# A change to a kernel

A Trainium2 kernel in raw Bass. Each change is traced through the code before it is run; then its result is given, and at the end why.

## The inputs

From the reference program:

~~~python
kernel_name = 'mk_vit_tower_postln_d1_tok_img768_r4_7d75a7'
~~~

The reference program's inputs, by name, type and shape:

~~~text
x: float32 [64, 3, 224, 224]
L0_tok_cls_token: float32 [1, 1, 192]
L0_tok_W: float32 [192, 6912]
L0_tok_b: float32 [192]
L0_attn_W_attn: float32 [192, 576]
L0_attn_b_attn: float32 [576]
L0_attn_W_proj: float32 [192, 192]
L0_attn_b_proj: float32 [192]
L0_ffn_ln1_g: float32 [192]
L0_ffn_ln1_b: float32 [192]
L0_ffn_qkv_w: float32 [576, 192]
L0_ffn_proj_w: float32 [192, 192]
L0_ffn_proj_b: float32 [192]
L0_ffn_ln2_g: float32 [192]
L0_ffn_ln2_b: float32 [192]
L0_ffn_gate_w: float32 [8, 192]
L0_ffn_gate_b: float32 [8]
L0_ffn_w1: float32 [8, 768, 192]
L0_ffn_b1: float32 [8, 768]
L0_ffn_w2: float32 [8, 192, 768]
L0_ffn_b2: float32 [8, 192]
~~~

## The kernel

This version passes the check below. Parts that the changes do not touch are left out, as marked.

~~~python
from contextlib import ExitStack
import numpy as np
import concourse.bass as bass
from concourse import mybir
F32 = mybir.dt.float32
I32 = mybir.dt.int32
ALU = mybir.AluOpType
ACT = mybir.ActivationFunctionType
AX_X = mybir.AxisListType.X
P = 128
BATCH, CHANNELS, SIDE = 64, 3, 224
IMGS = BATCH * CHANNELS
HALF = SIDE // 2
CROP = 192
FREQ = CROP // 2 + 1
PAIR = 2 * FREQ
BINS = 16
BIN = CROP * CROP // BINS
CHUNKS = BIN // P
DIM = 192
SEQ = BINS + 1
ROWS = FREQ * PAIR
EPS = 1e-5
TOKENS = BATCH * SEQ
TG_IMGS = 6
TG = TG_IMGS * SEQ
TGROUPS = -(-BATCH // TG_IMGS)
HEADS, HEAD = 12, 16
SLOT = 32
KH = DIM // 2
# ... lines 31 to 36 stand in the diff
NC = TT // 3
MT = TOKENS * TOPK // P + EXPERTS - 1
SHARE_T = TT - 1
TAIL = TOKENS - SHARE_T * P
def constants():
    y = np.arange(HALF)[:, None] + 0.5
    k = np.arange(FREQ)[None, :]
    angle = 2.0 * np.pi * ((2 * y * k) % (2 * SIDE)) / (2 * SIDE)
    dft = np.concatenate([np.cos(angle), np.sin(angle)], 1).astype(np.float32)
    gy, gx = np.meshgrid(np.arange(CROP), np.arange(CROP), indexing="ij")
    dist = np.sqrt((gx - CROP / 2.0) ** 2 + (gy - CROP / 2.0) ** 2).reshape(-1)
    order = np.argsort(dist, kind="stable")
    ky, kx = (gy - CROP // 2).reshape(-1)[order], (gx - CROP // 2).reshape(-1)[order]
    sign = (ky * kx < 0).astype(np.int64)
    row = (np.abs(kx) * 2 + sign) * FREQ + np.abs(ky)
    rank_row = np.ascontiguousarray(row.reshape(BINS * CHUNKS, P).T.astype(np.int32))
    pos = np.arange(SEQ)[:, None].astype(np.float32)
    div = np.exp(np.arange(0, DIM, 2).astype(np.float32) * (-np.log(10000.0) / DIM))
    pe = np.zeros((SEQ, DIM), np.float32)
    pe[:, 0::2] = np.sin(pos * div)
    pe[:, 1::2] = np.cos(pos * div)
    tok = np.arange(TG)
    own = tok[:, None] // SEQ == tok[None, :] // SEQ
    causal = own & (tok[:, None] >= tok[None, :])
    masks = np.stack([np.where(m, 0.0, -1e30) for m in (causal, own)], 1).astype(np.float32)
    n = np.arange(P)
    e = np.arange(EXPERTS)
    return {"dft": dft, "rank_row": rank_row, "masks": masks, "identity": np.eye(P, dtype=np.float32),
            "ring_pos": pe[1:].reshape(BINS // 2, 2, 1, DIM).repeat(BATCH, 2).transpose(1, 2, 0, 3).reshape(
                P, BINS // 2, DIM),
            "cls_pos": pe[None, 0],
            "own": (np.arange(KH)[:, None] // HEAD == np.arange(HPH)).astype(np.float32),
            "before": (n[:, None] < n[None, :]).astype(np.float32), "all_ones": np.ones((P, P), np.float32),
            "iota": np.tile(np.arange(MT, dtype=np.float32), (P, 1)),
            "multiples": np.tile(P * np.arange(TT, dtype=np.float32), (P, 1)),
            "not_past": np.tile((e[None, :] <= e[:, None]).astype(np.float32), (P, 1, 1))}
def at_least(eng, sem, n):
    if not (isinstance(n, int) and n <= 0):
        eng.wait_ge(sem, n)
# ... lines 76 to 100 left out
def spectrum(nc, ctx, sem, xh, table, dft_in):
    sb = lambda name, shape, dt=F32: ctx.enter_context(nc.sbuf_tensor(name, shape, dt))
    R = sb("power", [FREQ, PAIR, R_GROUPS * G_IMGS])
# ... lines 104 to 128 left out
    def program_sync(sp):
        sp.dma_start(dft[:, :], dft_in).then_inc(dft_in_s, 16)
        sp.sem_inc(root_room, R_GROUPS)
        def load(g, j):
            at_least(sp, fold_done, g - Y_RING + 1)
            at_least(sp, odd_fold, g - Y_RING + 1)
            sp.dma_start(img[:, j % Y_RING, :, :].rearrange("p h n -> p h n"),
                         xh[:, :, bass.ds(g * G_IMGS * SIDE, G_IMGS * SIDE)].rearrange("h p n -> p h n")
                         ).then_inc(img_in[j % Y_RING], 16)
        def part_of(p, lo, n, rows):
            images = slice(G_IMGS * ([0] + PASS_ENDS)[p], G_IMGS * PASS_ENDS[p])
            offset = R_GROUPS * G_IMGS if p == PASSES - 1 else 0
            held = slice(images.start - offset, images.stop - offset)
            dst = table.rearrange("(l r) i -> l r i", l=FREQ)[:, :, images]
            sp.dma_start(dst[rows, bass.ds(lo, n)], R[:, :, held][rows, bass.ds(lo, n)]).then_inc(stored[p], 16)
        all_but_one, last_row = slice(0, FREQ - 1), slice(FREQ - 1, FREQ)
# ... lines 145 to 169 left out
    def program_pool(pool):
        def fold_group(g, j):
            pool.wait_ge(img_in[j % Y_RING], g // Y_RING * 16 + 16)
            at_least(pool, dft1_done, (g - FOLD_RING + 1) * UPG)
            pool.tensor_tensor(fold[:, j % FOLD_RING, 0], img[:, j % Y_RING, 0], img[:, j % Y_RING, 1], ALU.add
                               ).then_inc(fold_done, 1)
        def sum_group(g, j):
            pool.wait_ge(sq_done, UPG * (g + 1))
            at_least(pool, root_done, g - SS_RING + 1)
# ... lines 179 to 189 left out
    def program_tensor(pe):
        pe.wait_ge(dft_in_s, 16)
        def first_dft(u, j):
# ... lines 193 to 195 left out
            at_least(pe, folded_done, u - 1)
            for i in range(2):
                for chunk in range(2):
                    for part in range(2):
                        x0 = ((j % UPG) * 2 + i) * SIDE + chunk * HALF
                        col = chunk * PAIR + part * FREQ
                        last = pe.matmul(ps1[0:HALF, j % 2, i, col:col + FREQ],
                                         fold[:, j // UPG % FOLD_RING, part, x0:x0 + HALF],
                                         dft[:, part * FREQ:(part + 1) * FREQ], start=True, stop=True)
            last.then_inc(dft1_done, 1)
        def second_dft(u, j):
            pe.wait_ge(folded_done, u + 1)
            at_least(pe, uv_done, u - 1)
# ... lines 209 to 211 left out
            for part in range(2):
                last = pe.matmul(out[:, :, part * FREQ:(part + 1) * FREQ], dft[:, FREQ:PAIR],
                                 src[:, 1, :, (1 - part) * FREQ:(2 - part) * FREQ], start=True, stop=True)
# ... lines 215 to 221 left out
    def program_scalar(act):
        def far_copy(u, j):
            act.wait_ge(dft1_done, u + 1)
            at_least(act, folded_done, u - 1)
            act.activation(far[:, j % 2], ps1[0:HALF, j % 2, :, PAIR:2 * PAIR], ACT.Copy).then_inc(far_done, 1)
        def odd_copy(u, j):
            act.wait_ge(dft2_done, u + 1)
            at_least(act, uv_done, u - 1)
# ... lines 230 to 236 left out
        def root(g, j):
# ... lines 238 to 240 left out
            out = R[:, :, bass.ds(col, G_IMGS)].rearrange("p (s k) i -> p s i k", s=2)
# ... lines 242 to 256 left out
    def program_vector(dve):
        def fold_columns(u, j):
            dve.wait_ge(far_done, u + 1)
            at_least(dve, dft2_done, u - A_RING + 1)
            near = ps1[0:HALF, j % 2, :, 0:PAIR]
            for part, op in ((0, ALU.add), (1, ALU.subtract)):
                last = dve.tensor_tensor(folded[:, j % A_RING, part], near, far[:, j % 2], op)
            last.then_inc(folded_done, 1)
        def fold_odd(g, j):
            dve.wait_ge(img_in[j % Y_RING], g // Y_RING * 16 + 16)
            at_least(dve, dft1_done, (g - FOLD_RING + 1) * UPG)
            dve.tensor_tensor(fold[:, j % FOLD_RING, 1], img[:, j % Y_RING, 0], img[:, j % Y_RING, 1], ALU.subtract
                              ).then_inc(odd_fold, 1)
        def combine(u, j):
            dve.wait_ge(odd_done, u + 1)
            if j % UPG == 0:
                at_least(dve, ss_done, u - (UV_RING - 1) * UPG)
            even = ps2[0:FREQ, j % 2, 0, 0:2 * PAIR].rearrange("p (i c) -> p i c", i=2)
            i0 = (j % UPG) * 2
            for part, op in ((0, ALU.subtract), (1, ALU.add)):
                last = dve.tensor_tensor(uv[:, j // UPG % UV_RING, part, i0:i0 + 2, :], even, odd[:, j % 2], op)
# ... lines 278 to 289 left out
def tokens_of_rings(nc, ctx, sem, rank_row, index_in, a, table, raw, W, xT, qk, spectrum_done):
    ps = W["psum"]
    sb = lambda name, shape, dt=F32: ctx.enter_context(nc.sbuf_tensor(name, shape, dt))
# ... lines 293 to 305 left out
    adds_in, adds_set, cls_set, cls_stored, gate = (
# ... lines 307 to 311 left out
    def program_sync(sp):
        spectrum_done(sp)
        def load_index(q, j):
            at_least(sp, rows_used, (q - 1) * CHUNKS)
            sp.dma_start(rank_row[:, j % 2, :], a["rank_row"][:, bass.ds(q * 2 * CHUNKS, 2 * CHUNKS)]
# ... lines 317 to 326 left out
        def store(q, j):
            sp.wait_ge(tok_out, q + 1)
            for half in range(2):
                sp.dma_start(raw.rearrange("(b s) e -> b s e", s=SEQ)[:, bass.ds(2 * q + half + 1, 1), :],
# ... lines 331 to 341 left out
    def program_pool(pool):
        spectrum_done(pool)
        def step(n, j):
            at_least(pool, rows_used, n - RING + 1)
# ... lines 346 to 348 left out
            pool.sem_inc(gate, 1)
            for half in range(2):
                pool.indirect_dma_start(
                    out=rows[:, j % RING, half, :], out_offset=None, in_=table,
                    in_offset=bass.IndirectOffsetOnAxis(
# ... lines 354 to 356 left out
    def by_position(buf, first, count):
        return buf[0:KH, :, 0:TOKENS].rearrange("p h (b s) -> p h s b", s=SEQ)[:, :, bass.ds(first, count), :]
    def program_tensor(pe):
        pe.wait_ge(wt_in, 16 * CHANNELS)
        def turn(b, j):
# ... lines 362 to 369 left out
            for h in range(2):
                last = pe.transpose(ps[0:KH, 2, h * P:h * P + rows_of], source[:, h * KH:(h + 1) * KH],
                                    W["identity"][0:rows_of, 0:rows_of])
            last.then_inc(turned, 1)
        def project(b, j):
            pe.wait_ge(batch_set, b + 1)
            at_least(pe, qk_out, b)
# ... lines 377 to 382 left out
        def step(n, j):
# ... lines 384 to 389 left out
            if chunk == 0:
                at_least(pe, tok_out, (n - CHUNKS) // CHUNKS)
# ... lines 392 to 401 left out
    def program_scalar(act):
        act.wait_ge(W["in"], W["in_n"])
        def batch(b, j):
# ... lines 405 to 408 left out
            part = ps[0:KH, 2, 0:2 * P].rearrange("p (h n) -> p h n", h=2)[:, :, 0:n]
            act.activation(by_position(xT, first, count), part.rearrange("p h (s b) -> p h s b", b=BATCH), ACT.Copy)
            at_least(act, batch_mm, b - 1)
            act.activation(batchT[:, j % 2, :, 0:n], part, ACT.Copy).then_inc(batch_set, 1)
            act.wait_ge(batch_mm, b + 1)
            for t in range(4):
                last = act.activation(by_position(qk, first, count)[:, t], ps[0:KH, 3, t * P:t * P + n].rearrange(
                    "p (s b) -> p s b", b=BATCH), ACT.Identity, bias=W["bqk"][:, t:t + 1])
            last.then_inc(qk_out, 1)
        pipeline(act, batch, 2, [(2, PAIRS, 2)], PAIRS + 1)
    def program_vector(dve):
# ... lines 420 to 425 left out
        def step(q, j):
            dve.wait_ge(rows_used, (q + 1) * CHUNKS)
            at_least(dve, tok_stored[j % 2], q // 2 * 32)
            if not isinstance(q, int) or q >= 2:
                dve.wait_ge(turned, q)
            dve.tensor_tensor(tok[:, j % 2, None, :], ps[:, j % 2, None, 0:DIM], ring_pos[:, bass.ds(q, 1), :], ALU.add
# ... lines 432 to 472 left out
        last = dve.bn_stats(st[:, t, :], x[:, t, :])
# ... lines 474 to 476 left out
        last = dve.bn_aggr(mv[:, t, :], st[:, t, :])
# ... lines 478 to 481 left out
        last = dve.tensor_scalar(out[:, t, :], x[:, t, :], mv[:, t, 0:1], mv[:, t, 1:2], ALU.subtract, ALU.mult)
    last.then_inc(sem, 1)
def attention(sem, name, W, B, layer, raw, x_all, ready):
    S = lambda n: sem(f"{name}_{n}")
    psum = W["psum"]
# ... lines 487 to 493 left out
    scores_psum = psum[0:TG, 0:4, 0:HEADS // 4 * TG]
    probs_psum = psum[0:TG, 4:7, 0:HEADS // 3 * TG]
# ... lines 496 to 522 left out
    def program_sync(sp):
        if not L1:
            ready(sp)
            for c in range(NC):
                full = min((c + 1) * 3, TOKENS // P)
                sp.dma_start(x_all[:, c * 3:full, :],
                             raw[c * TC:full * P, :].rearrange("(t p) e -> p t e", p=P)).then_inc(raw_in[c], 16)
            sp.dma_start(x_all[0:TAIL, TT - 1, :], raw[SHARE_T * P:TOKENS, :]).then_inc(raw_in[NC - 1], 16)
    def program_pool(pool):
# ... lines 532 to 542 left out
        for c in range(NC if L1 else NC + 1):
# ... lines 544 to 549 left out
            if L1:
                pool.wait_ge(z_done, 3 * (c + 1))
                part = slice(c * 3, c * 3 + 3)
                pool.tensor_tensor(x_all[:, part, :], z[:, part, :], x_all[:, part, :], ALU.add).then_inc(twice, 1)
    def program_tensor(pe):
        pe.wait_ge(W["in"], W["in_n"])
        def x_transposes(c):
            pe.wait_ge(xin_done, c + 1)
            at_least(pe, xT_done, 2 * c)
            for h in range(2):
                for i in range(3):
                    last = pe.transpose(psum[0:KH, h, i * P:(i + 1) * P], xin[:, c * 3 + i, h * KH:(h + 1) * KH],
                                        W["identity"])
            last.then_inc(x_tr, 1)
        def projections(c):
            pe.wait_ge(xT_done, 2 * (c + 1))
            for t in range(4):
                n = c * 4 + t
                at_least(pe, qk_done, n - QK_BANKS + 1)
                for h in range(2):
                    last = pe.matmul(psum[0:KH, 2 + n % QK_BANKS, 0:TC], W["wqk"][:, h, t * KH:(t + 1) * KH],
                                     xT[0:KH, h, c * TC:(c + 1) * TC], start=(h == 0), stop=(h == 1))
                last.then_inc(qk_mm, 1)
        def project_v(g):
            at_least(pe, v_done, g - 1)
            for h in range(2):
                last = pe.matmul(psum[0:TG, 6 + g % 2, 0:DIM], xT[0:KH, h, g * TG:(g + 1) * TG],
# ... lines 577 to 589 left out
        def scores(g):
            pe.wait_ge(k_ready, g + 1)
            at_least(pe, masked, g)
# ... lines 593 to 597 left out
        def p_transposes(g):
# ... lines 599 to 602 left out
            at_least(pe, pT_done, g)
            for n in range(HEADS):
                last = pe.transpose(probs_psum[:, n // 4, n % 4 * TG:(n % 4 + 1) * TG], s[:, g % 4, n, :],
                                    W["identity"][0:TG, 0:TG])
            last.then_inc(p_tr, 1)
        def values(g):
            pe.wait_ge(pT_done, g + 1)
            at_least(pe, oT_done, g)
            for n in range(HEADS):
                slot = n % HPH // 2
                last = pe.matmul(psum[slot * SLOT:(slot + 1) * SLOT, 7, n // HPH * TG:(n // HPH + 1) * TG],
                                 v[:, g, n, :], pT[:, g % 2, n, :], start=(n % 2 == 0), stop=(n % 2 == 1))
            last.then_inc(av, 1)
        def out_projection(t):
# ... lines 617 to 620 left out
            at_least(pe, z_done, t - 1)
            for h in range(2):
                last = pe.matmul(psum[:, t % 2, 0:DIM], xT[0:KH + h, h, t * P:(t + 1) * P],
                                 W["wp"][0:KH + h, h, :], start=(h == 0), stop=(h == 1))
            last.then_inc(proj, 1)
        def t_transposes(c):
            pe.wait_ge(normed, c + 1)
            at_least(pe, tT_done, 2 * c)
            for h in range(2):
                for i in range(3):
                    last = pe.transpose(psum[0:KH, 4 + h, i * P:(i + 1) * P],
                                        W["normed"][:, c * 3 + i, h * KH:(h + 1) * KH], W["identity"])
            last.then_inc(t_tr, 1)
        def router_logits(c):
            pe.wait_ge(tT_done, 2 * (c + 1))
            for t in range(c * 3, c * 3 + 3):
                for h in range(2):
                    last = pe.matmul(psum[:, 2, t * EXPERTS:(t + 1) * EXPERTS], W["tT"][:, h, t * P:(t + 1) * P],
                                     W["gate"][:, h, :], start=(h == 0), stop=(h == 1))
# ... lines 640 to 647 left out
    def program_scalar(act):
        act.wait_ge(W["in"], W["in_n"])
        def copy_xT(c):
            act.wait_ge(x_tr, c + 1)
            for h in range(2):
                act.activation(xT[0:KH, h, c * TC:(c + 1) * TC], psum[0:KH, h, 0:TC], ACT.Identity,
                               scale=W["g1"][:, h:h + 1], bias=W["b1"][:, h:h + 1]).then_inc(xT_done, 1)
        def copy_qk(c):
            for t in range(4):
                n = c * 4 + t
                act.wait_ge(qk_mm, n + 1)
                act.activation(qk[:, t, c * TC:(c + 1) * TC], psum[0:KH, 2 + n % QK_BANKS, 0:TC], ACT.Copy
                               ).then_inc(qk_done, 1)
        def own_rows(g):
            at_least(act, sc_mm, g - 1)
            for n in range(HPH):
                last = act.activation(k_own[:, g % 2, :, n, :], qk[:, 2:4, g * TG:(g + 1) * TG], ACT.Identity,
                                      scale=W["own"][:, n:n + 1])
# ... lines 666 to 682 left out
        def exponent(g):
            act.wait_ge(less, g + 1)
            act.activation(s[:, g % 4], s[:, g % 4], ACT.Exp, scale=SCALE).then_inc(exped, 1)
        def copy_pT(g):
            act.wait_ge(p_tr, g + 1)
            at_least(act, av, g - 1)
            act.activation(pT[:, g % 2].rearrange("p (b h) t -> p b (h t)", b=3), probs_psum, ACT.Copy
                           ).then_inc(pT_done, 1)
        def copy_oT(g):
            act.wait_ge(av, g + 1)
            act.activation(xT[0:KH, :, g * TG:(g + 1) * TG], psum[0:KH, 7, 0:2 * TG].rearrange("p (h t) -> p h t", h=2),
                           ACT.Copy).then_inc(oT_done, 1)
        by_groups([(3, exponent), (0, later_own_rows), (5, copy_pT), (6, copy_oT)])
        if L1:
            for c in range(NC):
                act.wait_ge(t_tr, c + 1)
                for h in range(2):
                    act.activation(W["tT"][:, h, c * TC:(c + 1) * TC], psum[0:KH, 4 + h, 0:TC], ACT.Identity,
                                   scale=W["g2"][:, h:h + 1], bias=W["b2"][:, h:h + 1]).then_inc(tT_done, 1)
    def program_vector(dve):
        dve.wait_ge(W["in"], W["in_n"])
        for g in range(G):
            dve.wait_ge(v_mm, g + 1)
            for odd in range(2):
                out = v[:, g, :, odd * HEAD:(odd + 1) * HEAD].rearrange("p (n o) d -> p n o d", o=2)[:, :, odd, :]
                part = psum[0:TG, 6 + g % 2, 0:DIM].rearrange("p (n o d) -> p n o d", o=2, d=HEAD)[:, :, odd, :]
                if L1:
                    last = dve.tensor_copy(out, part)
                else:
                    bias = W["bv"].rearrange("p (n o d) -> p n o d", o=2, d=HEAD)[:, :, odd, :]
                    last = dve.tensor_tensor(out, part, bias, ALU.add)
            last.then_inc(v_done, 1)
        def mask_and_max(g):
            dve.wait_ge(sc_mm, g + 1)
            at_least(dve, p_tr, g - 3)
# ... lines 718 to 722 left out
            at_least(dve, less, g - 3)
            dve.tensor_reduce(mx[:, g % 4, :], s[:, g % 4], AX_X, ALU.max).then_inc(maxed, 1)
        def sums(g):
            dve.wait_ge(exped, g + 1)
            at_least(dve, shared_out, g - 3)
            dve.tensor_reduce(rs[:, g % 4, :], s[:, g % 4], AX_X, ALU.add).then_inc(summed, 1)
            dve.wait_ge(summed, 2 * g + 1)
            dve.reciprocal(rs[:, g % 4, :], rs[:, g % 4, :]).then_inc(summed, 1)
        by_groups([(2, mask_and_max), (3, sums)])
        for c in range(NC + 1 if L1 else NC + 2):
            if c < NC:
                if not L1:
                    dve.wait_ge(raw_in[c], 32 if c == NC - 1 else 16)
                for t in range(c * 3, c * 3 + 3):
                    dve.wait_ge(proj, t + 1)
                    dve.tensor_tensor(z[:, t, :], psum[:, t % 2, 0:DIM], x_all[:, t, :], ALU.add
                                      ).then_inc(z_done, 1)
                dve.wait_ge(z_done, 3 * (c + 1))
                statistics(dve, c, z, st, mv, stat1)
            if 1 <= c <= NC:
                normalise(dve, c - 1, z, mv, W["normed"] if L1 else x_all, pow1, normed)
                if not L1:
                    dve.wait_ge(normed, c)
                    statistics(dve, c - 1, x_all, B["st_next"], B["mv_next"], stat0)
            if not L1 and c >= 2:
                normalise(dve, c - 2, x_all, B["mv_next"], W["normed"], pow0, xin_done)
        dve.wait_ge(normed, NC)
    def done(eng):
        eng.wait_ge(normed, NC)
        if L1:
            eng.wait_ge(tT_done, 2 * NC)
            eng.wait_ge(twice, NC)
    return program_sync, program_pool, program_tensor, program_scalar, program_vector, done
def experts(nc, ctx, sem, W, x_all, xs, ys, out, attention_done):
    sb = lambda n, shape, dt=F32: ctx.enter_context(nc.sbuf_tensor(f"moe_{n}", shape, dt))
# ... lines 758 to 766 stand in the diff
    logits = sb("logits", [P, TT, EXPERTS])
    top = sb("top", [P, TT, 8])
    topi = sb("topi", [P, TT, 8], mybir.dt.uint32)
    topf = sb("topf", [P, TT, TOPK])
    e21 = sb("e21", [P, TT])
    den = sb("den", [P, TT])
    share = sb("share", [P, TT, TOPK])
    pick = sb("pick", [P, TOPK, TT, EXPERTS])
    cw = sb("cw", [P, TT, EXPERTS])
    cwT = sb("cwT", [EXPERTS, TPAD])
    both = sb("both", [P, TT + 1, EXPERTS])
    count = sb("count", [P, EXPERTS])
    over = sb("over", [P, EXPERTS, TT])
    tiles = sb("tiles", [P, EXPERTS])
    upto = sb("upto", [P, EXPERTS, EXPERTS])
    end = sb("end", [P, EXPERTS])
    start = sb("start", [P, EXPERTS])
    place = sb("place", [P, TT, EXPERTS])
    picked = sb("picked", [P, TOPK, TT, EXPERTS])
    slot_f = sb("slot_f", [P, TOPK, TT])
    slot = sb("slot", [P, TOPK, TT], I32)
    past = sb("past", [1, MT, EXPERTS])
    tile_f = sb("tile_f", [1, MT])
    tile_expert = sb("tile_expert", [1, MT], I32)
    st = sb("st", [P, TT, 6])
    mv = sb("mv", [P, TT, 2])
    psum = W["psum"]
    w2_in, route_mm, route, e_done, counted, slot_done = (
        S("w2_in"), S("route_mm"), S("route"), S("e_done"), S("counted"), S("slot"))
    sent, row_in, x_tr, rowT_done, w1_set, h_mm, g_done, y_mm, y_done = (
        S("sent"), [S(f"row_in{i}") for i in range(4)], S("x_tr"), S("rowT"), S("w1_set"), S("h_mm"), S("g_done"),
        S("y_mm"), S("y"))
    y_stored = [S(f"y_stored{i}") for i in range(4)]
    gathered = [S(f"gathered{t}") for t in range(TT)]
    cw_set, cw_tr, cwT_done, b2_mm, biased = S("cw_set"), S("cw_tr"), S("cwT"), S("b2_mm"), S("biased")
    rows_set, summed, stat, powed, final, out_done = (
        S("rows_set"), S("summed"), S("stat"), S("pow"), S("final"), S("out"))
    U = 4
    ROUTE_MARKS = 16
    HALVES = 2
    def tile_rows(t):
        return P if t < SHARE_T else TAIL
    def by_tiles(eng, parts):
        lags = max(lag for lag, _ in parts)
        def step(n, j):
            for lag, f in parts:
                if not isinstance(n, int) or lag <= n < MT + lag:
                    f(n - lag, (j - lag) % U)
        first = 2 * U
        pipeline(eng, step, first, [(first, MT, U)], MT + lags)
    def expert_of(i, engine):
        return nc.values_load(tile_expert[0:1, bass.ds(i, 1)], engines=[engine], min_val=0, max_val=EXPERTS - 1,
                              skip_runtime_bounds_check_because="the table is clamped to the last expert")
    def program_sync(sp):
        attention_done(sp)
        for e in range(0, EXPERTS, 2):
            sp.dma_start(w2[:, e:e + 2], W["w2"][e * HT:(e + 2) * HT].rearrange("(e m) p n -> p e m n", m=HT)
                         ).then_inc(w2_in, 16)
# ... lines 825 to 831 stand in the diff
        by_tiles(sp, [(0, load), (3, store)])
        flat = out.rearrange("b s e -> (b s) e")
        for c in range(NC):
            sp.wait_ge(final, c + 1)
            full = min((c + 1) * 3, SHARE_T)
            sp.dma_start(flat[c * TC:full * P, :].rearrange("(t p) e -> p t e", p=P), normed[:, c * 3:full, :]
                         ).then_inc(out_done, 16)
        sp.dma_start(flat[SHARE_T * P:TOKENS, :], normed[0:TAIL, SHARE_T, :]).then_inc(out_done, 16)
        sp.wait_ge(out_done, 16 * (NC + 1))
    def program_pool(pool):
        pool.wait_ge(W["xs_set"], 16)
        pool.wait_ge(slot_done, 1)
        for t in range(TT):
            for k in range(TOPK):
                n = tile_rows(t)
                pool.indirect_dma_start(out=xs, out_offset=bass.IndirectOffsetOnAxis(ap=slot[0:n, k, t, None], axis=0),
                                        in_=normed[0:n, t, :], in_offset=None).then_inc(sent, 16)
        for j in range(4):
            pool.wait_ge(y_stored[j], 16 * (MT // 4))
        pool.wait_ge(rows_set, 1)
        for t in range(TT):
            for k in range(TOPK):
                n = tile_rows(t)
                pool.indirect_dma_start(out=back[0:n, t, k, :], out_offset=None, in_=ys,
                                        in_offset=bass.IndirectOffsetOnAxis(ap=slot[0:n, k, t, None], axis=0)
                                        ).then_inc(gathered[t], 16)
        for c in range(NC):
            pool.wait_ge(stat, 2 * (c + 1))
            inverse_root(pool, W, mv[:, c * 3:c * 3 + 3, 1:2], powed, 2 * c)
    def program_tensor(pe):
        attention_done(pe)
        pe.wait_ge(W["in"], W["in_n"])
        pe.wait_ge(counted, 1)
        pe.matmul(psum[:, 1, 0:(TT + 1) * EXPERTS], W["before"], both[:, :, :].rearrange("p t e -> p (t e)"),
                  start=True, stop=False)
        for ahead in range(TT):
            later = TT - ahead
            last = pe.matmul(psum[:, 1, (ahead + 1) * EXPERTS:(TT + 1) * EXPERTS].rearrange("p (t e) -> p t e", t=later),
                             W["all_ones"], both[:, ahead, None, :].to_broadcast([P, later, EXPERTS]),
                             start=False, stop=(ahead == TT - 1))
        last.then_inc(route_mm, 1)
        pe.wait_ge(cw_set, 1)
        for t in range(TT):
            last = pe.transpose(psum[0:EXPERTS, 3 + t // 4, t % 4 * P:(t % 4 + 1) * P], cw[:, t, :], W["identity"])
        last.then_inc(cw_tr, 1)
        for t in range(TT):
            if t == 0:
                pe.wait_ge(cwT_done, 3)
            at_least(pe, biased, t - 1)
            pe.matmul(psum[:, 6 + t % 2, 0:DIM], cwT[:, t * P:(t + 1) * P], W["b2"], start=True, stop=True
                      ).then_inc(b2_mm, 1)
        pe.wait_ge(biased, TT)
        pe.wait_ge(w2_in, 16 * EXPERTS // 2)
# ... lines 885 to 905 stand in the diff
            pe.wait_ge(g_done, 2 * (i + 1))
            at_least(pe, y_done, i - 1)
            for m in range(HT):
                last = pe.matmul(psum[:, 6 + j % 2, 0:DIM], hT[:, j % 2, m * P:(m + 1) * P],
                                 w2[:, bass.ds(e, 1), m, :].rearrange("p a n -> p (a n)"),
                                 start=(m == 0), stop=(m == HT - 1))
            last.then_inc(y_mm, 1)
        by_tiles(pe, [(0, row_transposes), (1, hidden), (2, results)])
    def program_scalar(act):
        act.wait_ge(route, 3)
        act.activation(e21[:, :], e21[:, :], ACT.Exp).then_inc(e_done, 1)
        act.wait_ge(cw_tr, 1)
        for b in range(3):
            n = min(4, TT - 4 * b) * P
            act.activation(cwT[:, b * 4 * P:b * 4 * P + n], psum[0:EXPERTS, 3 + b, 0:n], ACT.Copy).then_inc(cwT_done, 1)
        def copy_rowT(i, j):
# ... lines 922 to 940 stand in the diff
        dve.wait_ge(W["logits_mm"], NC)
        c.did(dve.tensor_tensor(logits[:, :, :], psum[:, 2, 0:TT * EXPERTS].rearrange("p (t e) -> p t e", t=TT),
                                W["gate_b"][:, None, :].to_broadcast([P, TT, EXPERTS]), ALU.add))
        c.wait()
        for t in range(TT):
            last = dve.max(top[:, t, :], logits[:, t, :])
        c.did(last)
        c.wait()
        c.did(dve.tensor_tensor(e21[:, :], top[:, :, 1], top[:, :, 0], ALU.subtract))
        for t in range(TT):
            last = dve.max_index(topi[:, t, :], top[:, t, :], logits[:, t, :])
        c.did(last)
        c.wait()
        c.did(dve.tensor_copy(topf[:, :, :], topi[:, :, 0:TOPK]))
        c.wait()
        for k in range(TOPK):
            last = dve.tensor_tensor(pick[:, k], W["iota"][:, None, 0:EXPERTS].to_broadcast([P, TT, EXPERTS]),
                                     topf[:, :, k, None].to_broadcast([P, TT, EXPERTS]), ALU.is_equal)
        c.did(last)
        c.wait()
        c.did(dve.tensor_tensor(both[:, 0:TT, :], pick[:, 0], pick[:, 1], ALU.add))
        c.wait()
        dve.memset(both[:, TT, :], 0.0)
        dve.memset(both[TAIL:P, SHARE_T, :], 0.0).then_inc(counted, 1)
        dve.wait_ge(e_done, 1)
        c.did(dve.tensor_scalar(den[:, :], e21[:, :], 1.0, None, ALU.add))
        c.wait()
        c.did(dve.reciprocal(share[:, :, 0], den[:, :]))
        c.wait()
        c.did(dve.tensor_tensor(share[:, :, 1], e21[:, :], share[:, :, 0], ALU.mult))
        dve.wait_ge(route_mm, 1)
        c.did(dve.tensor_copy(count[:, :], psum[:, 1, TT * EXPERTS:(TT + 1) * EXPERTS]))
        c.wait()
        c.did(dve.tensor_tensor(over[:, :, :], count[:, :, None].to_broadcast([P, EXPERTS, TT]),
# ... lines 975 to 978 left out
        c.did(dve.tensor_tensor(upto[:, :, :], tiles[:, None, :].to_broadcast([P, EXPERTS, EXPERTS]), W["not_past"],
                                ALU.mult))
        c.wait()
        c.did(dve.tensor_reduce(end[:, :], upto[:, :, :], AX_X, ALU.add))
        c.wait()
        dve.tensor_tensor(start[:, :], end[:, :], tiles[:, :], ALU.subtract).then_inc(sh, 1)
        dve.tensor_tensor(past[:, :, :], end[0:1, None, :].to_broadcast([1, MT, EXPERTS]),
                          W["iota"][0:1, 0:MT, None].to_broadcast([1, MT, EXPERTS]), ALU.is_le).then_inc(sh, 1)
        dve.wait_ge(sh, 2)
        dve.tensor_reduce(tile_f[:, :], past[:, :, :], AX_X, ALU.add).then_inc(sh, 1)
        dve.scalar_tensor_tensor(out=place[:, :, :], in0=start[:, None, :].to_broadcast([P, TT, EXPERTS]),
                                 scalar=float(P), in1=psum[:, 1, 0:TT * EXPERTS].rearrange("p (t e) -> p t e", t=TT),
                                 op0=ALU.mult, op1=ALU.add).then_inc(sh, 1)
        dve.wait_ge(sh, 4)
        dve.tensor_scalar(tile_f[:, :], tile_f[:, :], float(EXPERTS - 1), None, ALU.min).then_inc(sh, 1)
        for k in range(TOPK):
            dve.tensor_tensor(picked[:, k], pick[:, k], place[:, :, :], ALU.mult).then_inc(sh, 1)
        dve.wait_ge(sh, 5 + TOPK)
        dve.tensor_reduce(slot_f[:, :, :], picked[:, :, :, :], AX_X, ALU.add).then_inc(sh, 1)
        dve.wait_ge(sh, 6 + TOPK)
        c.did(dve.tensor_copy(slot[:, :, :], slot_f[:, :, :]))
        c.wait()
        dve.sem_inc(slot_done, 1)
        dve.tensor_copy(tile_expert[:, :], tile_f[:, :]).then_inc(slot_done, 1)
        c.end()
        for k in range(TOPK):
            dve.tensor_tensor(picked[:, k], pick[:, k], share[:, :, k, None].to_broadcast([P, TT, EXPERTS]),
                              ALU.mult).then_inc(sh, 1)
        dve.wait_ge(sh, 6 + 2 * TOPK)
        dve.tensor_tensor(cw[:, :, :], picked[:, 0], picked[:, 1], ALU.add).then_inc(cw_set, 1)
        for t in range(TT):
            dve.wait_ge(b2_mm, t + 1)
            dve.tensor_tensor(x_all[:, t, :], psum[:, 6 + t % 2, 0:DIM], x_all[:, t, :], ALU.add).then_inc(biased, 1)
        dve.wait_ge(slot_done, 2)
# ... lines 1013 to 1019 stand in the diff
            dve.tensor_copy(y[:, j, :], psum[:, 6 + j % 2, 0:DIM]).then_inc(y_done, 1)
        by_tiles(dve, [(0, place_w1), (2, copy_y)])
        for c in range(NC + 1):
            if c < NC:
                for t in range(c * 3, c * 3 + 3):
                    dve.wait_ge(gathered[t], 16 * TOPK)
                    for k in range(TOPK):
                        dve.scalar_tensor_tensor(out=x_all[:, t, :], in0=back[:, t, k, :], scalar=share[:, t, k:k + 1],
                                                 in1=x_all[:, t, :], op0=ALU.mult, op1=ALU.add).then_inc(summed, 1)
                        dve.wait_ge(summed, t * TOPK + k + 1)
                statistics(dve, c, x_all, st, mv, stat)
            if c >= 1:
                normalise(dve, c - 1, x_all, mv, normed, powed, final)
    sh = S("sh")
    return program_sync, program_pool, program_tensor, program_scalar, program_vector
# ... lines 1035 to 1041 stand in the diff
    raw = dram("ring_tokens", TOKENS, DIM)
    xs = dram("expert_inputs", MT * P, DIM)
    ys = dram("expert_outputs", MT * P, DIM)
    with ExitStack() as ctx:
        sem = lambda name: ctx.enter_context(nc.semaphore(name))
        rank_row = ctx.enter_context(nc.sbuf_tensor("rank_row", [P, 2, 2 * CHUNKS], I32))
        index_in = [sem(f"index_in{i}") for i in range(2)]
        with ExitStack() as first:
            *spec, stored, root_done = spectrum(nc, first, sem, a["x"], table, a["dft"])
        def spectrum_done(eng):
            eng.wait_ge(root_done, GROUPS)
            for s in stored[:-1]:
                eng.wait_ge(s, STORES)
            eng.wait_ge(stored[-1], 32)
        sb = lambda n, shape, dt=F32: ctx.enter_context(nc.sbuf_tensor(n, shape, dt))
        psum = ctx.enter_context(nc.psum_tensor("psum", [P, 8, 512], F32))
        minus_half = sb("minus_half", [P, 1])
        zeros = sb("zeros", [P, DIM])
        x_all = sb("x_all", [P, TT, DIM])
        half_set, ones_set, zeros_set, pad_set, v_pad_set, loaded, xs_set = (
            sem("half_set"), sem("ones_set"), sem("zeros_set"), sem("pad_set"), sem("v_pad_set"), sem("loaded"), sem("xs_set"))
        shared = {"psum": psum, "minus_half": minus_half[:, :], "half_set": half_set, "ones_set": ones_set,
                  "pad_set": pad_set, "v_pad_set": v_pad_set, "in": loaded,
                  "tT": sb("tT", [KH, 2, TPAD]), "normed": sb("normed", [P, TT, DIM]), "z": sb("z", [P, TT, DIM])}
        xT, qk = sb("xT", [KH + 1, 2, TPAD]), sb("qk", [KH, 4, TPAD])
        shared.update(xT=xT, qk=qk, qk_out=sem("qk_out"))
        loads = []
        def constant(name, shape, *, source=None, broadcast=False):
            buf = sb(f"c_{name}", shape)
            src = a[source or name]
            loads.append((buf[:], src.to_broadcast(shape) if broadcast else src))
            return buf[:]
        for name, shape in (("identity", [P, P]), ("own", [KH, HPH]), ("before", [P, P]), ("all_ones", [P, P]),
                            ("iota", [P, MT]), ("multiples", [P, TT]), ("not_past", [P, EXPERTS, EXPERTS])):
            shared[name] = constant(name, shape)
        masks = constant("masks", [TG, 2, TG])
        layers = []
        for l in range(2):
            w = dict(shared, mask=masks[:, l, :])
            for n, rows, cols in (("wqk", KH, 2 * DIM), ("wv", KH, DIM), ("wp", KH + 1, DIM)):
                w[n] = sb(f"c_{n}{l}", [rows, 2, cols])[:]
                loads.append((w[n][0:KH], a[f"{n}{l}"].rearrange("(h p) e -> p h e", h=2)))
            loads.append((w["wp"][KH:KH + 1, 1, :], a[f"bp{l}"]))
            layers.append(w)
        layers[0]["bqk"] = constant("bqk0", [KH, 4])
        layers[0]["bv"] = constant("bv0", [TG, DIM], broadcast=True)
        for key, name in (("g1", "g1"), ("b1", "be1"), ("g2", "g2"), ("b2", "be2")):
# ... lines 1089 to 1104 stand in the diff
        with ExitStack() as second:
            rings = tokens_of_rings(nc, second, sem, rank_row, index_in, a, table, raw, layers[0], xT, qk, spectrum_done)
        rings_done, rings_in = rings[-2:]
        with ExitStack() as third:
            bufs = attention_buffers(lambda n, shape: third.enter_context(nc.sbuf_tensor(n, shape, F32)))
        att0 = attention(sem, "a0", layers[0], bufs, 0, raw, x_all, rings_done)
        att1 = attention(sem, "a1", layers[1], bufs, 1, raw, x_all, att0[-1])
        moe_p = experts(nc, ctx, sem, moe, x_all, xs, ys, out, att1[-1])
        block = ctx.enter_context(nc.Block())
        @block.sync
        def _(sp):
            for q in range(2):
                sp.dma_start(rank_row[:, q, :], a["rank_row"][:, q * 2 * CHUNKS:(q + 1) * 2 * CHUNKS]
                             ).then_inc(index_in[q], 16)
            spec[0](sp)
            rings[0](sp)
            att0[0](sp)
            moe_p[0](sp)
        @block.gpsimd
        def _(pool):
            spec[1](pool)
            rings[1](pool)
            rings_done(pool)
            att0[1](pool)
            att0[-1](pool)
            att1[1](pool)
            moe_p[1](pool)
        @block.tensor
        def _(pe):
            spec[2](pe)
            spectrum_done(pe)
            rings[2](pe)
            att0[2](pe)
            att0[-1](pe)
            att1[2](pe)
            moe_p[2](pe)
        @block.scalar
        def _(act):
            spec[3](act)
            spectrum_done(act)
            act.wait_ge(rings_in, 16 * CHANNELS)
            for dst, src in loads:
                act.dma_start(dst, src).then_inc(loaded, 16)
            act.wait_ge(zeros_set, 1)
            act.dma_start(xs.rearrange("(t p) e -> p t e", p=P), zeros[:, None, :].to_broadcast([P, MT, DIM])
                          ).then_inc(xs_set, 16)
            rings[3](act)
            rings_done(act)
            att0[3](act)
            att0[-1](act)
            att1[3](act)
            moe_p[3](act)
        @block.vector
        def _(dve):
            spec[4](dve)
            spectrum_done(dve)
# ... lines 1161 to 1167 stand in the diff
            rings[4](dve)
            rings_done(dve)
            dve.memset(bufs["v"][:], 0.0).then_inc(v_pad_set, 1)
            dve.wait_ge(v_pad_set, 1)
            att0[4](dve)
            att0[-1](dve)
            att1[4](dve)
            moe_p[4](dve)
def kernel(**inputs):
    import concourse.bacc as _bacc
    from concourse.bass_utils import run_bass_kernel_spmd as _run
    i = {n: np.asarray(v) for n, v in inputs.items()}
    x = np.roll(i["x"], (BATCH // 2, CHANNELS // 2), axis=(0, 1))
# ... lines 1181 to 1186 stand in the diff
        cls=i["L0_tok_cls_token"].reshape(1, DIM), w_tok=i["L0_tok_W"].T, b_tok=i["L0_tok_b"][None],
        wqk0=wa[:, :2 * DIM], wv0=wa[:, 2 * DIM:], bqk0=ba[:2 * DIM].reshape(4, KH).T, bv0=ba[None, 2 * DIM:],
        wp0=i["L0_attn_W_proj"], bp0=i["L0_attn_b_proj"][None],
        wqk1=wf[:, :2 * DIM], wv1=wf[:, 2 * DIM:], wp1=i["L0_ffn_proj_w"].T, bp1=i["L0_ffn_proj_b"][None],
# ... lines 1191 to 1198 stand in the diff
    for n in INPUTS:
        v = np.ascontiguousarray(arrays[n])
        feed[f"in_{n}"] = v
        aps[n] = nc.dram_tensor(f"in_{n}", v.shape, mybir.dt.from_np(v.dtype), kind="ExternalInput").ap()
    out = nc.dram_tensor("out_0", (BATCH, SEQ, DIM), F32, kind="ExternalOutput").ap()
    build(nc, aps, out)
    return _run(nc, [feed], core_ids=[0]).results[0]["out_0"]
~~~

## The check

Each version is built for the chip and then run in the instruction-level simulator with its race detector on. The run must end, and the outputs must be finite and agree with the reference within bounds. A version can fail by a data race, a semaphore race, a deadlock, NaN or inf, wrong values, a read of memory that it has not written, or a refusal by the build. The simulator fills memory that was never written with NaN and refuses most reads of bytes that still belong to an earlier tile.

## Change 1, to the kernel above

~~~diff
--- before.py
+++ after.py
@@ -31,6 +31,8 @@
 SCALE = HEAD ** -0.5
 EXPERTS, HIDDEN, TOPK = 8, 768, 2
 HT = HIDDEN // P
+REST = DIM - P
+W1_COLS = HIDDEN + HIDDEN // 2 + HT
 TT = -(-TOKENS // P)
 TPAD = TT * P
 TC = 3 * P
@@ -758,9 +760,9 @@
     S = lambda n: sem(f"moe_{n}")
     w1, normed = W["w1_buf"], W["normed"]
     w2 = sb("w2", [P, EXPERTS, HT, DIM])
-    rowin = sb("rowin", [P, 4, DIM])
-    rowT = sb("rowT", [KH + 1, 2, 2, P])
-    w1_now = sb("w1_now", [KH + 1, 2, 2, HIDDEN])
+    rowin = sb("rowin", [P, 4, 2 * P])
+    rowT = sb("rowT", [P, 2, 2, P])
+    w1_now = sb("w1_now", [P, 2, W1_COLS])
     hT = sb("hT", [P, 2, HIDDEN])
     y = sb("y", [P, 4, DIM])
     back = sb("back", [P, TT, TOPK, DIM])
@@ -825,7 +827,8 @@
         sp.wait_ge(sent, 16 * TOPK * TT)
         def load(i, j):
             at_least(sp, x_tr, i - 3)
-            sp.dma_start(rowin[:, j, :], xs[bass.ds(i * P, P), :]).then_inc(row_in[j], 16)
+            sp.dma_start(rowin[:, j, 0:DIM], xs[bass.ds(i * P, P), :]).then_inc(row_in[j], 16)
+            sp.dma_start(rowin[:, j, DIM:2 * P], xs[bass.ds(i * P, P), P:DIM]).then_inc(row_in[j], 16)
         def store(i, j):
             sp.wait_ge(y_done, i + 1)
             sp.dma_start(ys[bass.ds(i * P, P), :], y[:, j, :]).then_inc(y_stored[j], 16)
@@ -885,21 +888,24 @@
         pe.wait_ge(slot_done, 2)
         pe.wait_ge(rows_set, 1)
         def row_transposes(i, j):
-            pe.wait_ge(row_in[j], i // 4 * 16 + 16)
+            pe.wait_ge(row_in[j], i // 4 * 32 + 32)
             at_least(pe, rowT_done, 2 * i)
-            for k in range(2):
-                last = pe.transpose(psum[0:KH, 0, k * P:(k + 1) * P], rowin[:, j, k * KH:(k + 1) * KH], W["identity"])
+            pe.transpose(psum[:, 0, 0:P], rowin[:, j, 0:P], W["identity"])
+            last = pe.transpose(psum[:, 0, P:2 * P], rowin[:, j, P:2 * P], W["identity"])
             last.then_inc(x_tr, 1)
         def hidden(i, j):
             pe.wait_ge(rowT_done, 2 * (i + 1))
             pe.wait_ge(w1_set, i + 1)
             at_least(pe, g_done, 2 * (i - 1))
+            def block_of(m):
+                return psum[:, 1 + j % 2 * 2 + m % 2, m // 2 * P:(m // 2 + 1) * P]
             for m in range(HT):
-                for k in range(2):
-                    last = pe.matmul(psum[:, 1 + j % 2 * 2 + m // 3, m % 3 * P:(m % 3 + 1) * P],
-                                     w1_now[0:KH + k, j % 2, k, m * P:(m + 1) * P], rowT[0:KH + k, j % 2, k, :],
-                                     start=(k == 0), stop=(k == 1))
-                if m % 3 == 2:
+                pe.matmul(block_of(m), w1_now[:, j % 2, m * P:(m + 1) * P], rowT[:, j % 2, 0, :], start=(m < 2), stop=False)
+            for m in range(HT):
+                part = slice(m % 2 * REST, (m % 2 + 1) * REST)
+                last = pe.matmul(block_of(m), w1_now[part, j % 2, HIDDEN + m // 2 * P:HIDDEN + (m // 2 + 1) * P],
+                                 rowT[part, j % 2, 1, :], start=False, stop=(m >= HT - 2))
+                if m >= HT - 2:
                     last.then_inc(h_mm, 1)
         def results(i, j):
             e = expert_of(i, mybir.EngineType.PE)
@@ -922,19 +928,21 @@
             act.wait_ge(x_tr, i + 1)
             at_least(act, h_mm, 2 * (i - 1))
             for k in range(2):
-                act.activation(rowT[0:KH, j % 2, k, :], psum[0:KH, 0, k * P:(k + 1) * P], ACT.Identity,
-                               scale=W["g2"][:, k:k + 1], bias=W["be2"][:, k:k + 1]).then_inc(rowT_done, 1)
+                act.activation(rowT[:, j % 2, k, :], psum[:, 0, k * P:(k + 1) * P], ACT.Identity,
+                               scale=W["g2_rows"][:, k:k + 1], bias=W["be2_rows"][:, k:k + 1]).then_inc(rowT_done, 1)
         def gelu(i, j):
             at_least(act, y_mm, i - 1)
-            for m in range(HALVES):
-                act.wait_ge(h_mm, 2 * i + m + 1)
-                act.activation(hT[:, j % 2, m * TC:(m + 1) * TC], psum[:, 1 + j % 2 * 2 + m, 0:TC], ACT.Gelu
-                               ).then_inc(g_done, 1)
+            act.wait_ge(h_mm, 2 * (i + 1))
+            for m in range(HT):
+                last = act.activation(hT[:, j % 2, m * P:(m + 1) * P],
+                                      psum[:, 1 + j % 2 * 2 + m % 2, m // 2 * P:(m // 2 + 1) * P], ACT.Gelu,
+                                      bias=w1_now[:, j % 2, W1_COLS - HT + m, None])
+                if m % 3 == 2:
+                    last.then_inc(g_done, 1)
         by_tiles(act, [(0, copy_rowT), (1, gelu)])
     def program_vector(dve):
         attention_done(dve)
         dve.wait_ge(W["in"], W["in_n"])
-        dve.memset(rowT[KH:KH + 1], 1.0)
         dve.memset(back[:, SHARE_T], 0.0).then_inc(rows_set, 1)
         c = Chain(dve, route, ROUTE_MARKS)
         c.begin(0)
@@ -1013,7 +1021,7 @@
         def place_w1(i, j):
             e = expert_of(i, mybir.EngineType.DVE)
             at_least(dve, h_mm, 2 * (i - 1))
-            dve.tensor_copy(w1_now[:, j % 2, None], w1[:, bass.ds(e, 1)]).then_inc(w1_set, 1)
+            dve.tensor_copy(w1_now[:, j % 2, None, :], w1[:, bass.ds(e, 1), :]).then_inc(w1_set, 1)
         def copy_y(i, j):
             dve.wait_ge(y_mm, i + 1)
             at_least(dve, y_stored[j], i // 4 * 16)
@@ -1035,7 +1043,7 @@
 INPUTS = ["dft", "rank_row", "ring_pos", "cls_pos", "masks", "identity", "own", "before", "all_ones", "iota",
           "multiples", "not_past", "x", "cls", "w_tok", "b_tok",
           "wqk0", "wv0", "bqk0", "bv0", "wp0", "bp0", "wqk1", "wv1", "wp1", "bp1",
-          "g1", "be1", "g2", "be2", "gate", "gate_b", "w1", "b1", "w2", "b2"]
+          "g1", "be1", "g2", "be2", "gate", "gate_b", "w1", "w2", "b2", "g2_rows", "be2_rows"]
 def build(nc, a, out):
     dram = lambda name, rows, cols: nc.dram_tensor(name, (rows, cols), F32, kind="Internal").ap()
     table = dram("power_table", ROWS, IMGS)
@@ -1089,16 +1097,14 @@
             layers[1][key] = constant(name, [KH, 2])
         gate = sb("c_gate", [KH, 2, EXPERTS])[:]
         loads.append((gate, a["gate"].rearrange("(h p) e -> p h e", h=2)))
-        w1_buf = sb("c_w1", [KH + 1, EXPERTS, 2, HIDDEN])
-        unused_row = w1_buf[KH:KH + 1, :, 0, :]
+        w1_buf = sb("c_w1", [P, EXPERTS, W1_COLS])
         for e in range(EXPERTS):
-            loads.append((w1_buf[0:KH, e], a["w1"][e * 2:(e + 1) * 2].rearrange("h p n -> p h n")))
-        loads.append((w1_buf[KH:KH + 1, :, 1, :], a["b1"]))
+            loads.append((w1_buf[:, e], a["w1"][:, e]))
         layers[1]["gate"], shared["logits_mm"] = gate, sem("logits_mm")
         layers[1]["logits_mm"] = shared["logits_mm"]
         layers[0]["xin_done"] = layers[1]["xin_done"] = sem("xin_done")
         moe = dict(shared, gate_b=constant("gate_b", [P, EXPERTS], broadcast=True), w1_buf=w1_buf,
-                   b2=constant("b2", [EXPERTS, DIM]), g2=layers[1]["g2"], be2=layers[1]["b2"],
+                   b2=constant("b2", [EXPERTS, DIM]), g2_rows=constant("g2_rows", [P, 2]), be2_rows=constant("be2_rows", [P, 2]),
                    w2=a["w2"], xs_set=xs_set)
         for w in layers + [moe]:
             w["in_n"] = 16 * len(loads)
@@ -1161,7 +1167,6 @@
             dve.memset(zeros[:, :], 0.0).then_inc(zeros_set, 1)
             dve.memset(minus_half[:, :], -0.5).then_inc(half_set, 1)
             dve.memset(xT[KH:KH + 1], 1.0).then_inc(ones_set, 1)
-            dve.memset(unused_row, 0.0)
             dve.memset(xT[0:KH, :, TOKENS:TPAD], 0.0)
             dve.memset(qk[:, :, TOKENS:TPAD], 0.0)
             dve.memset(x_all[TAIL:P, TT - 1, :], 0.0).then_inc(pad_set, 1)
@@ -1181,6 +1186,8 @@
     x = x.transpose(2, 0, 1, 3).reshape(SIDE, IMGS, SIDE)
     x = np.concatenate([x[:, :, :HALF], x[:, :, :HALF - 1:-1]], 2)
     wa, wf, ba = i["L0_attn_W_attn"], i["L0_ffn_qkv_w"].T, i["L0_attn_b_attn"]
+    w1 = i["L0_ffn_w1"].transpose(0, 2, 1)
+    by_rows = lambda v: np.stack([v[:P], np.concatenate([v[P:], v[P:]])], 1)
     arrays = dict(
         constants(),
         x=np.stack([x[:HALF], x[:HALF - 1:-1]]).reshape(2, HALF, IMGS * SIDE),
@@ -1191,8 +1198,9 @@
         g1=i["L0_ffn_ln1_g"].reshape(2, KH).T, be1=i["L0_ffn_ln1_b"].reshape(2, KH).T,
         g2=i["L0_ffn_ln2_g"].reshape(2, KH).T, be2=i["L0_ffn_ln2_b"].reshape(2, KH).T,
         gate=i["L0_ffn_gate_w"].T, gate_b=i["L0_ffn_gate_b"][None],
-        w1=i["L0_ffn_w1"].transpose(0, 2, 1).reshape(EXPERTS * 2, KH, HIDDEN),
-        b1=i["L0_ffn_b1"][None],
+        g2_rows=by_rows(i["L0_ffn_ln2_g"]), be2_rows=by_rows(i["L0_ffn_ln2_b"]),
+        w1=np.concatenate([w1[:, :P], w1[:, P:].reshape(EXPERTS, REST, HT // 2, 2, P).transpose(0, 3, 1, 2, 4).reshape(
+            EXPERTS, P, HIDDEN // 2), i["L0_ffn_b1"].reshape(EXPERTS, HT, P).transpose(0, 2, 1)], 2).transpose(1, 0, 2),
         w2=i["L0_ffn_w2"].transpose(0, 2, 1).reshape(EXPERTS * HT, P, DIM), b2=i["L0_ffn_b2"])
     nc = _bacc.Bacc("TRN2", target_bir_lowering=False, num_devices=1)
     feed, aps = {}, {}
~~~

### Trace

1. The diff, hunk by hunk.
 - Constants: REST = 192-128 = 64, W1_COLS = 768+384+6 = 1158.
 - Buffers: rowin [128,4,256], rowT [128,2,2,128], w1_now [128,2,1158].
 - SP load: two DMAs per tile on row_in[j].
 - PE: wait of 32 per round, 128-wide transposes into bank 0, hidden in two passes over banks 1-4, h_mm raised at m=4 and m=5.
 - ACT: copy_rowT over 128 partitions with g2_rows/be2_rows; gelu in six blocks, with its bias read from w1_now.
 - DVE: rowT memset dropped; place_w1 copies 1158 columns under the old wait.
 - INPUTS, w1_buf [128,8,1158], loads, moe dict; the unused_row memset dropped.
 - Host: w1 layout, by_rows.

2. Space. w1_buf goes from 49152 to 37056 bytes per partition, w1_now from 12288 to 9264, rowin from 3072 to 4096, rowT stays at 2048, and two [128,2] constants come in. The total shrinks.

3. Row loads. The first DMA fills columns 0..191. The second puts `xs[..., P:DIM]` (64 columns) into 192..255. So rowin[:, j, 128:256] holds features 128..191 twice, and all 256 columns are written before the transposes read them. Can the shared semaphore pass early? Two DMAs give 32 per visit. Tile 0 waits for 32, tile 4 (slot 0 again) for 64. Load 4 first waits for x_tr >= 1, that is, for tile 0's transposes, which themselves needed the full 32. No later increment can fill a partial count. The last tiles follow the same formula. Closed by `pe.wait_ge(row_in[j], i // 4 * 32 + 32)`.

4. Transposes and rowT. Two [128,128] outputs fill bank 0, columns 0..255. ACT reads them with [128,1] scale and bias. by_rows gives column 0 = v[0:128], and column 1 = v[128:192] stacked twice, matching the duplicated partitions. Tile i+1's transposes wait for rowT_done >= 2(i+1), so ACT has left bank 0. The new constants are appended to `loads` inside the moe dict, before `w["in_n"] = 16 * len(loads)`, and ACT waits for in_n in `program_scalar` of attention before reaching the experts. No unwritten scale is read.

5. Host layout. w1 is [8,192,768] after its transpose. The tail reshapes to [8,64,3,2,128], is transposed to [8,2,64,3,128], then to [8,128,384]: partition = (m%2)*64 + r, column = (m//2)*128 + c. PE reads `part = slice(m % 2 * REST, ...)` and `HIDDEN + m // 2 * P`: the same map. b1 as [8,6,128], transposed to [8,128,6], fills columns 1152..1157, and W1_COLS-HT+m = 1152+m. After transpose(1,0,2) the array is [128,8,1158], matching each load `w1_buf[:, e]`. Values agree.

6. PSUM accumulation. For even j, block_of gives bank 1 at columns 0,128,256 for m=0,2,4 and bank 2 for m=1,3,5. Does starting only m=0 and m=1 lose anything? The Trainium skill's page on PSUM says a first_mm clears the bits of the whole bank in the written quadrants, and that later groups in it may omit the flag on disjoint columns: clear bits make them overwrite. m=2 and m=4 overwrite fresh columns; the second pass then adds. No start falls after the first two matmuls, so no partial sum is lost.

7. Row tiles. Even m uses partitions 0..63, odd m uses 64..127; both operands share `part`. The same page warns that different row tiles must not write one bank at once. Even m always writes bank 1 (or 3), odd m bank 2 (or 4), so concurrent row tiles land in different banks. Closed by `1 + j % 2 * 2 + m % 2`.

8. h_mm and g_done. Each hidden raises h_mm twice, at m=4 and m=5; gelu waits for 2(i+1), which covers both banks. g_done rises at m=2 and m=5, still two per tile. hidden(i) waits for g_done 2(i-1), so banks of tile i-2 have been read in full. results(i) waits for 2(i+1). The counts balance, with no cycle.

9. Removed memsets. rowT row 96 no longer serves as a ones row, and every rowT row is now written by copy_rowT. The `back` memset still raises rows_set. unused_row is gone, and all of w1_buf is loaded. Nothing is left unwritten.

10. w1_now readers. Before, only PE's hidden read w1_now, so `at_least(dve, h_mm, 2 * (i - 1))` protected it: place_w1(i) waits until hidden(i-2) is finished. Now gelu also reads it: `bias=w1_now[:, j % 2, W1_COLS - HT + m, None]`, on ACT, after hidden. Does anything make DVE wait for gelu(i-2) before the slot is overwritten?
 - i=0 and i=1: no positive wait, fresh slots.
 - i=2: place_w1(2) writes w1_now slot 0 after h_mm >= 2. gelu(0) reads slot 0 columns 1152..1157 after h_mm >= 2 as well. The same event releases both engines.

11. Is there a transitive order at i=2? DVE's step order is place_w1(n), copy_y(n-2). Step 2 runs place_w1(2) before copy_y(0), so no y_mm wait has occurred yet. The DVE waits so far cover nothing of gelu(0). ACT's gelu(0) has `at_least(act, y_mm, -1)`, no wait, and nothing from DVE's step 2. Both start off h_mm = 2: gelu(0) runs six ACTIVATEs while DVE copies all 1158 columns over the bias columns. The accesses overlap in bytes and are unordered.

12. A middle trip, i=10. Before place_w1(10), DVE ran copy_y(7), which waited for y_mm >= 8. results(7) had needed g_done >= 16, that is, gelu(7). gelu(8) reads slot 0, the slot place_w1(10) writes, and only h_mm >= 18 stands between them; that proves hidden(8), not gelu(8). The last tile i=MT-1 has the same gap against gelu(MT-3). The wait that would cover ACT's read, one on g_done, does not occur in DVE's code.

13. Operands and shapes. The bias is a [128,1] SBUF pointer, legal for ACT. tensor_copy has matching [128,1,1158] on each side. The K=64 matmuls start at 0 or 64, legal row positions. No refusal is seen.

14. Weighing. The layouts, PSUM bits, row tiles and counts hold. The one fault is a write-after-read on w1_now between DVE's place_w1(i) and ACT's gelu(i-2), unordered from tile 2 on every schedule. Wrong bias values could follow when consecutive experts differ, but the missing order comes first. The forecast is a data race.

Verdict before the run: it fails with a data race (chance of passing: 4 in 100).

### Result

The version failed with a data race.

~~~text
RaceCondition: Single-core race (core 0)
WRITE(moe_w1_now) without proper synchronization with prior op READ(moe_w1_now) which is Activation instruction #657, but this WRITE is only synchronized with Activation instructions through #654.
Prior Instruction I-5234 : ACT Activation wait:S[moe_h_mm]>=2 out=[dt.float32@moe_hT_set:[[1536, 128], [1, 128]]] in=[dt.float32@psum_set+512:[[4096, 128], [1, 128]], dt.float32@moe_w1_now_set+1152:[[2316, 128], [1, 1]], 1, 0] func=ActivationFunctionType.Gelu 
Current Instruction I-6307 : DVE TensorCopy out=[dt.float32@moe_w1_now_set:[[2316, 128], [1, 1158]]] in=[dt.float32@c_w1_set:R[DVE_tmp_6312][[9264, 128], [1, 1158]]]  update:S[moe_w1_set]++1
~~~

## Trying a fix

Steps 10 to 12 found this fault: I-5234 is gelu(0) reading bias column 1152 under `moe_h_mm` >= 2, and I-6307 is `place_w1` overwriting all 1158 columns. DVE must also wait for `g_done`, directly before `tensor_copy`, the only write that reuses a `w1_now` slot.

~~~diff
--- before.py
+++ after.py
@@ -1022,4 +1022,5 @@
             e = expert_of(i, mybir.EngineType.DVE)
             at_least(dve, h_mm, 2 * (i - 1))
+            at_least(dve, g_done, 2 * (i - 1))
             dve.tensor_copy(w1_now[:, j % 2, None, :], w1[:, bass.ds(e, 1), :]).then_inc(w1_set, 1)
         def copy_y(i, j):
~~~

A `g_done` count of 2(i-1) includes the m == 5 increment of gelu(i-2), so all six bias reads precede the copy. gelu(i-2) needs w1_set only through i-1, raised before `place_w1(i)`, and y_mm through i-3, so no cycle appears. The kept h_mm wait still orders the PE reads. What remains is a value or PSUM fault hidden behind the race; the layouts and bits traced clean, so a pass is expected. Chance of passing: 91 in 100.

The patched version passed the check.

The run confirms that DVE's missing wait on gelu was the fault; the patched version was not run on a chip. The patch cures it: `place_w1(i)` now follows gelu(i-2). It gives up their overlap. The kept `h_mm` wait adds no order, since gelu waits for `2 * (i + 1)` on `h_mm` itself; replacing that wait with the one on `g_done` should be another mend.

## Why change 1 failed

The engine that overwrites a slot must wait until every reader of it on another engine has completed. This rests on the overview page of the Trainium skill: engines run in parallel and synchronise only through semaphores. The passing kernel added b1 inside the matmul through a ones row, so PE alone read `w1_now` and the wait on `h_mm` was enough. A chip could use another expert's bias; not run.

The trace in hindsight. The trace forecast the failure and its cause rightly. Step 10 decided it by spotting the new ACT reader, and step 11 named the exact pair, gelu(0) against `place_w1(2)`.

The counts in steps 2, 3, 8 and 12 hold on recounting. The patched version adds one wait and changes nothing else, so its pass bears out, in the simulator, the host layout, the omitted starts, the row tiles and the shared `row_in` count of steps 3 to 9. It settles nothing about them on a chip.

To carry over. When a change gives a double-buffered slot a reader on another engine, check that the overwrite is ordered after that reader's completion, by a wait on it or through a chain of waits, and not just after the event that lets the reader start.
